# A change to a kernel

A Trainium2 kernel in raw Bass. Each change is traced through the code before it is run; then its result is given, and at the end why.

## The inputs

From the reference program:

~~~python
kernel_name = 'mk_adaln_attn_ffn_d1_seqx_r8_05dfe0'
~~~

The reference program's inputs, by name, type and shape:

~~~text
x: float32 [32, 128, 128]
cond_512: float32 [32, 64]
L0_cond_weight: float32 [128, 128]
L0_cond_bias: float32 [128]
L0_cond_affine_w: float32 [128, 64]
L0_cond_affine_b: float32 [128]
L0_attn_W_in: float32 [128, 128]
L0_attn_b_in: float32 [128]
L0_attn_W_out: float32 [128, 128]
L0_attn_b_out: float32 [128]
L0_attn_decay: float32 []
L0_attn_mix: float32 []
L0_cond2_k_aff_w: float32 [128, 64]
L0_cond2_k_aff_b: float32 [128]
L0_cond2_k_w: float32 [128, 128]
L0_cond2_k_b: float32 [128]
L0_cond2_o_aff_w: float32 [128, 64]
L0_cond2_o_aff_b: float32 [128]
L0_cond2_o_w: float32 [128, 128]
L0_cond2_o_b: float32 [128]
L0_ffn_gate_w: float32 [128, 8]
L0_ffn_w1: float32 [8, 128, 512]
L0_ffn_b1: float32 [8, 512]
L0_ffn_w2: float32 [8, 512, 128]
L0_ffn_b2: float32 [8, 128]
~~~

## The kernel

This version passes the check below. Parts that the changes do not touch are left out, as marked.

~~~python
from contextlib import ExitStack
import concourse.bass as bass
from concourse import mybir
F32 = mybir.dt.float32
U32 = mybir.dt.uint32
ALU = mybir.AluOpType
ACT = mybir.ActivationFunctionType
AX = mybir.AxisListType.X
P = 128
CLAMP = 256.0
EPS = 1e-8
def adaln_attn_ffn(
    nc, x, cond, cw, c_bias, c_affw, c_affb, w_in, b_in, w_out, b_out, decay, mix,
    k_affw, k_affb, k_w, k_b, o_affw, o_affb, o_w, o_b, gate_w, w1, b1, w2, b2, out,
):
    B, L, C = x.shape
    WD = cond.shape[1]
    NE, _, F = w1.shape
    H, D = 16, C // 16
    assert L == P and C == P and D == 8
    G = 4
    GT = G * L
    NG = B // G
    NO = H // 2 + 1
    WRAP = H // 2
    UW = WRAP + H
    NLO = 3
    KQ = 4
    NCH = H // KQ
    FK = F // P
    T = B * L
    CAP = T + P
    NS = (T + NE * (P - 1)) // P
    RW = 2 * C + 2
    CZ, CX, CWT, CID = 0, C, 2 * C, 2 * C + 1
    SKIP = 2 * T
    xg = x.rearrange("(g k) t c -> g t k c", k=G)
    out_rows = out.rearrange("b t c -> (b t) c")
    rows_dram = nc.dram_tensor("expert_rows", (NE * CAP + P, RW), F32, kind="Internal").ap()
    with ExitStack() as ctx:
        def sb(name, shape, dt=F32):
            return ctx.enter_context(nc.sbuf_tensor(name, shape, dt))
        def sem(name):
            return ctx.enter_context(nc.semaphore(name))
        bank = [ctx.enter_context(nc.psum_tensor(f"bank{i}", [P, 512], F32)) for i in range(6)]
        ps_e = ctx.enter_context(nc.psum_tensor("ps_e", [P, H, G, H], F32))
        ps_a, ps_b, ps_av, ps_c, ps_d, ps_l = bank
# ... lines 48 to 51 left out
        lower = sb("lower", [P, P])
        ones = sb("ones", [P, P])
# ... lines 54 to 60 left out
        matsT = sb("matsT", [P, 5, P])
# ... lines 62 to 65 left out
        vec = sb("vec", [P, 8])
        scal = sb("scal", [P, 4])
        decayt = sb("decayt", [P, L])
        mods = sb("mods", [P, 3, 2, B])
        styles, demod = mods[:, :, 0, :], mods[:, :, 1, :]
        mod_a = [sb(f"mod_a{p}", [P, 2, 2, G]) for p in range(2)]
# ... lines 72 to 78 left out
        gatew = sb("gatew", [P, NE])
# ... lines 80 to 83 left out
        x_in = [sb(f"x_in{p}", [P, G, C]) for p in range(2)]
        xT = sb("xT", [P, GT])
        xm = sb("xm", [P, GT])
        yaff = sb("yaff", [P, GT])
        ypad = sb("ypad", [P, G, L + 1])
        ymix = sb("ymix", [P, GT])
        inp = sb("inp", [P, GT])
        hT = sb("hT", [P, GT])
        stT = sb("stT", [P, GT])
        x2T = sb("x2T", [P, GT])
        x2tok = sb("x2tok", [P, B, C])
        x2s = sb("x2s", [P, GT])
        kxT = sb("kxT", [P, GT])
        kext = [sb(f"kext{p}", [P, G, 2 * C]) for p in range(2)]
        qk = sb("qk", [P, NO, G, C])
        U = sb("U", [P, NO, G, UW])
        mx = sb("mx", [P, 3, G * H])
        sc = sb("sc", [P, H, G, H])
        e3 = sb("e3", [P, KQ, G, H])
        esum = sb("esum", [P, G * H])
        rinv = sb("rinv", [P, G * H])
        av = [sb(f"av{c}", [P, KQ, GT]) for c in range(H // KQ)]
        att = sb("att", [P, GT])
        attT = sb("attT", [P, GT])
        zT = sb("zT", [P, GT])
        rows = [sb(f"rows{p}", [P, G, RW]) for p in range(2)]
        lmax = sb("lmax", [P, G])
        ld = sb("ld", [P, G, NE])
        le = sb("le", [P, G, NE])
        lsum = sb("lsum", [P, G])
# ... lines 114 to 116 left out
        onehot = sb("onehot", [P, G + 1, NE])
        rank = sb("rank", [P, G, NE])
        mine = sb("mine", [P, G, NE])
        posf = sb("posf", [P, G])
        pos = [sb(f"pos{p}", [P, G], U32) for p in range(2)]
        base = sb("base", [P, NE])
# ... lines 123 to 158 left out
        s_xT_ps = sem("xT_ps")
        s_xT_sb = sem("xT_sb")
        s_xm_sb = sem("xm_sb")
        s_y_ps = sem("y_ps")
        s_y_aff = sem("y_aff")
        s_y_clip = sem("y_clip")
        s_y_mix = sem("y_mix")
        s_inp_sb = sem("inp_sb")
        s_h_ps = sem("h_ps")
        s_h_sb = sem("h_sb")
        s_st_sb = sem("st_sb")
        s_o_ps = sem("o_ps")
        s_x2_sb = sem("x2_sb")
        s_x2t_ps = sem("x2t_ps")
        s_x2tok_sb = sem("x2tok_sb")
        s_x2s_sb = sem("x2s_sb")
        s_kx_ps = sem("kx_ps")
        s_kxT_sb = sem("kxT_sb")
        s_kt_ps = sem("kt_ps")
        s_kext_sb = sem("kext_sb")
        s_qk_sb = sem("qk_sb")
        s_qkhi_sb = sem("qkhi_sb")
        s_ulo_sb = sem("ulo_sb")
        s_mod_a = sem("mod_a")
        s_mod_c = sem("mod_c")
        s_e3_sb = sem("e3_sb")
        s_av3_sb = sem("av3_sb")
        s_u_sb = sem("u_sb")
        s_u_wrap = sem("u_wrap")
        s_m_part = sem("m_part")
        s_m_sb = sem("m_sb")
        s_sc_sb = sem("sc_sb")
        s_e_sb = sem("e_sb")
        s_esum_sb = sem("esum_sb")
        s_rinv_sb = sem("rinv_sb")
        s_av_sb = sem("av_sb")
        s_av_ps = sem("av_ps")
        s_att_sb = sem("att_sb")
        s_at_ps = sem("at_ps")
        s_attT_sb = sem("attT_sb")
        s_z_ps = sem("z_ps")
        s_zT_sb = sem("zT_sb")
        s_zt_ps = sem("zt_ps")
        s_z_rows = sem("z_rows")
        s_lg_ps = sem("lg_ps")
        s_lmax_sb = sem("lmax_sb")
        s_ld_sb = sem("ld_sb")
        s_le_sb = sem("le_sb")
        s_lsum_sb = sem("lsum_sb")
# ... lines 208 to 210 left out
        s_oh_sb = sem("oh_sb")
        s_rank_ps = sem("rank_ps")
        s_rank_sb = sem("rank_sb")
        s_mine_sb = sem("mine_sb")
        s_posf_sb = sem("posf_sb")
        s_pos_sb = sem("pos_sb")
        s_rows_free = sem("rows_free")
        s_base_sb = sem("base_sb")
# ... lines 219 to 239 left out
        def due(n):
            return not isinstance(n, int) or n > 0
        def tiles(ap):
            return ap.rearrange("p (k t) -> p k t", k=G)
        def per_batch(table):
            return table.unsqueeze(2).to_broadcast([P, G, L])
# ... lines 246 to 251 left out
        def run_steps(eng, step):
            step(0, 0, True, True, False, False)
            step(1, 1, True, True, True, False)
            with eng.Fori(0, (NG - 4) // 2) as i:
                for u in range(2):
                    step(i * 2 + (2 + u), u, True, True, True, True)
            step(NG - 2, 0, True, True, True, True)
            step(NG - 1, 1, False, True, True, True)
            step(NG, 0, False, False, True, True)
            step(NG + 1, 1, False, False, False, True)
# ... lines 262 to 319 left out
        def _(gp):
# ... lines 321 to 340 left out
            def products(dst, o0, o1, kx):
                n = o1 - o0
                q = bass.AP(tensor=kx, offset=0, ap=[[G * 2 * C, P], [0, n], [2 * C, G], [1, C]])
                qo = bass.AP(tensor=kx, offset=o0 * D, ap=[[G * 2 * C, P], [D, n], [2 * C, G], [1, C]])
                return gp.tensor_tensor(dst, q, qo, ALU.mult)
            def modulations(g, u):
                gp.tensor_copy(mod_a[u][:, :, :, :], mods[:, 0:2, :, bass.ds(g * G, G)]).then_inc(s_mod_a, 1)
            modulations(0, 0)
            def step(s, u, do_h, do_a, do_b, do_c, do_d):
                ga, gb, gc, gd = s, s - 1, s - 2, s - 3
                if do_h:
                    modulations(s + 1, 1 - u)
                if do_c:
                    gp.tensor_copy(mod_c[u][:, :, :], mods[:, 2, :, bass.ds(gc * G, G)]).then_inc(s_mod_c, 1)
                if do_d:
                    gp.wait_ge(s_x2_rows, gd + 1)
                    gp.wait_ge(s_z_rows, gd + 1)
                    gp.wait_ge(s_pos_sb, gd + 1)
                    gp.nop(nofuse=True)
                    for k in range(G):
                        gp.indirect_dma_start(rows_dram[:, :], bass.IndirectOffsetOnAxis(ap=pos[1 - u][:, k:k + 1], axis=0),
                                              rows[1 - u][:, k, :], None).then_inc(scat[1 - u], 16)
                if do_a:
                    gp.wait_ge(s_x2_sb, ga + 1)
                    gp.tensor_tensor(tiles(x2s[:, :]), tiles(x2T[:, :]), per_batch(mod_a[u][:, 1, 0, :]), ALU.mult).then_inc(s_x2s_sb, 1)
                if do_b:
                    c = NCH - 1
                    kx = kext[1 - u]
                    gp.wait_ge(s_e3_sb, gb + 1)
                    if due(gb * NCH - 1):
                        gp.wait_ge(s_av_ps, gb * NCH - 1)
                    ec = e3[:, :, :, :].rearrange("p o k h -> p (o k h)").unsqueeze(2).to_broadcast([P, KQ * G * H, D])
                    vo = bass.AP(tensor=kx, offset=c * KQ * D, ap=[[G * 2 * C, P], [D, KQ], [2 * C, G], [1, C]])
                    gp.tensor_tensor(av[c][:, :, :].rearrange("p o (kh d) -> p (o kh) d", d=D), ec, vo, ALU.mult).then_inc(s_av3_sb, 1)
                if do_d:
                    gp.wait_ge(scat[1 - u], (gd + u + 1) * (8 * G))
                    gp.nop(nofuse=True)
                    gp.sem_inc(s_rows_free, 1)
                if do_a:
                    gp.wait_ge(s_kext_sb, ga + 1)
                    if due(ga):
                        gp.wait_ge(s_u_sb, ga)
                    products(qk[:, NLO:NO, :, :], NLO, NO, kext[u]).then_inc(s_qkhi_sb, 1)
            step(0, 0, True, True, False, False, False)
            step(1, 1, True, True, True, False, False)
            step(2, 0, True, True, True, True, False)
            with gp.Fori(0, (NG - 4) // 2) as i:
                step(i * 2 + 3, 1, True, True, True, True, True)
                step(i * 2 + 4, 0, True, True, True, True, True)
            step(NG - 1, 1, False, True, True, True, True)
            step(NG, 0, False, False, True, True, True)
            step(NG + 1, 1, False, False, False, True, True)
            step(NG + 2, 0, False, False, False, False, True)
            def send(i, u, n):
                gp.wait_ge(s_orow_sb, i + 1)
                gp.wait_ge(s_oid_sb, i + 1)
                gp.nop(nofuse=True)
                gp.indirect_dma_start(out_rows, bass.IndirectOffsetOnAxis(ap=oid[u][:, 0:1], axis=0), orow[u], None,
                                      bounds_check=T - 1, oob_is_err=False).then_inc(o_out[u], 16)
            with gp.Fori(0, NS // 3) as i:
                for u in range(3):
# ... lines 402 to 405 left out
        def _(pe):
            mm = nc.tensor.matmul
            def transpose4(dst, src):
                for k in range(G):
                    last = nc.tensor.transpose(dst[:, k * P:(k + 1) * P], src(k), ident[:, :])
                return last
# ... lines 412 to 424 left out
            for j in range(3):
                last = mm(ps_l[:, j * B:(j + 1) * B], sqT[:, j, :], styles2[:, j, :], start=True, stop=True)
            last.then_inc(s_dem_ps, 1)
            pe.wait_ge(s_gate_ld, 16)
            def value_sums(g, c):
                if c == NCH - 1:
                    pe.wait_ge(s_av3_sb, g + 1)
                else:
                    pe.wait_ge(s_av_sb, g * (NCH - 1) + (c + 1))
                if c == 0 and due(g):
                    pe.wait_ge(s_att_sb, g)
                for o in range(KQ):
                    last = mm(ps_av[:, :], ident[:, :], av[c][:, o, :], start=c == 0 and o == 0, stop=c == NCH - 2 and o == KQ - 1)
                last.then_inc(s_av_ps, 1)
            def head_turn(g, u):
                pe.wait_ge(x_ld[u], (g - u) * 8 + 16)
                if due(g):
                    pe.wait_ge(s_kext_sb, g)
                transpose4(ps_a, lambda k: x_in[u][:, k, :]).then_inc(s_xT_ps, 1)
            def head_product(g):
                pe.wait_ge(s_xm_sb, g + 1)
                mm(ps_b[:, :], matsT[:, 0, :], xm[:, :], start=True, stop=True).then_inc(s_y_ps, 1)
            head_turn(0, 0)
            head_product(0)
            def step(s, u, do_h, do_a, do_b, do_c):
                ga, gb, gc = s, s - 1, s - 2
                if do_a:
                    pe.wait_ge(s_inp_sb, ga + 1)
                    mm(ps_a[:, :], matsT[:, 1, :], inp[:, :], start=True, stop=True).then_inc(s_h_ps, 1)
                if do_c:
                    pe.wait_ge(s_att_sb, gc + 1)
                    transpose4(ps_c, lambda k: att[:, k * P:(k + 1) * P]).then_inc(s_at_ps, 1)
                if do_a:
                    pe.wait_ge(s_st_sb, ga + 1)
                    mm(ps_b[:, :], matsT[:, 2, :], stT[:, :], start=True, stop=True).then_inc(s_o_ps, 1)
                if do_c:
                    pe.wait_ge(s_attT_sb, gc + 1)
                    mm(ps_d[:, :], matsT[:, 4, :], attT[:, :], start=True, stop=True).then_inc(s_z_ps, 1)
                if do_a:
                    pe.wait_ge(s_x2_sb, ga + 1)
                    transpose4(ps_a, lambda k: x2T[:, k * P:(k + 1) * P]).then_inc(s_x2t_ps, 1)
                    pe.wait_ge(s_x2s_sb, ga + 1)
                    mm(ps_b[:, :], matsT[:, 3, :], x2s[:, :], start=True, stop=True).then_inc(s_kx_ps, 1)
                if do_c:
                    pe.wait_ge(s_zT_sb, gc + 1)
                    for k in range(G):
                        last = mm(ps_l[:, k * NE:(k + 1) * NE], zT[:, k * P:(k + 1) * P], gatew[:, :], start=True, stop=True)
                    last.then_inc(s_lg_ps, 1)
                    transpose4(ps_c, lambda k: zT[:, k * P:(k + 1) * P]).then_inc(s_zt_ps, 1)
                if do_b:
                    value_sums(gb, 0)
                if do_a:
                    pe.wait_ge(s_kxT_sb, ga + 1)
                    transpose4(ps_a, lambda k: kxT[:, k * P:(k + 1) * P]).then_inc(s_kt_ps, 1)
                if do_c:
                    pe.wait_ge(s_oh_sb, gc + 1)
                    oh = onehot[:, :, :].rearrange("p k e -> p (k e)")
                    mm(ps_l[:, 64:64 + (G + 1) * NE], lower[:, :], oh, start=True, stop=False)
                    for k in range(1, G + 1):
                        last = mm(ps_l[:, 64 + k * NE:64 + (G + 1) * NE], ones[:, :], oh[:, 0:(G + 1 - k) * NE], start=False, stop=k == G)
                    last.then_inc(s_rank_ps, 1)
                if do_h:
                    head_turn(s + 1, 1 - u)
                if do_b:
                    value_sums(gb, 1)
                if do_h:
                    head_product(s + 1)
                if do_b:
                    value_sums(gb, 3)
                    value_sums(gb, 2)
# ... lines 495 to 523 left out
            def down_expert(q, u):
                return table_entry(0, q * 3 + u, mybir.EngineType.PE, NE - 1)
# ... lines 526 to 555 left out
        def _(act):
# ... lines 557 to 577 left out
            def affine4(dst, src, scales, bias):
                for k in range(G):
                    last = a(dst[:, k * P:(k + 1) * P], src[:, k * P:(k + 1) * P], ACT.Identity,
                             scale=scales[:, k:k + 1], bias=bias)
                return last
            act.preload_act_table(ACT.Exp)
            act.wait_ge(s_setup_done, 1)
            def head_copies(g, u):
                act.wait_ge(s_mod_a, g + 1)
                act.wait_ge(s_xT_ps, g + 1)
                affine4(xm, ps_a, mod_a[u][:, 0, 0, :], 0.0).then_inc(s_xm_sb, 1)
                if due(g):
                    act.wait_ge(s_x2_sb, g)
                a(xT[:, :], ps_a[:, :], ACT.Copy).then_inc(s_xT_sb, 1)
            def head_demod(g, u):
                act.wait_ge(s_y_ps, g + 1)
                affine4(yaff, ps_b, mod_a[u][:, 0, 1, :], vec[:, 3:4]).then_inc(s_y_aff, 1)
            head_copies(0, 0)
            head_demod(0, 0)
            def step(s, u, do_h, do_a, do_b, do_c):
                ga, gb, gc = s, s - 1, s - 2
                if do_a:
                    act.wait_ge(s_y_clip, ga + 1)
                    a(tiles(ymix[:, :]), ypad[:, :, 1:L + 1], ACT.Copy, scale=scal[:, 1:2]).then_inc(s_y_mix, 1)
                if do_c:
                    act.wait_ge(s_rows_free, gc + 1)
                    a(rows[u][:, :, CX:CX + C], x2tok[:, bass.ds(gc * G, G), :], ACT.Copy)
                    a(rows[u][:, :, CID:CID + 1], tokid[:, bass.ds(gc * G, G)].unsqueeze(2), ACT.Copy).then_inc(s_x2_rows, 1)
                if do_a:
                    act.wait_ge(s_h_ps, ga + 1)
                    a(hT[:, :], ps_a[:, :], ACT.Relu, bias=vec[:, 4:5]).then_inc(s_h_sb, 1)
                if do_c:
                    act.wait_ge(s_mod_c, gc + 1)
                    act.wait_ge(s_at_ps, gc + 1)
                    affine4(attT, ps_c, mod_c[u][:, 0, :], 0.0).then_inc(s_attT_sb, 1)
                if do_b:
                    act.wait_ge(s_sc_sb, gb + 1)
                    a(ps_e[:, :, :, :], sc[:, :, :, :], ACT.Exp, scale=float(D) ** -0.5).then_inc(s_e_sb, 1)
                    a(e3[:, :, :, :], sc[:, H - KQ:H, :, :], ACT.Exp, scale=float(D) ** -0.5).then_inc(s_e3_sb, 1)
                if do_c:
                    act.wait_ge(s_z_ps, gc + 1)
                    affine4(zT, ps_d, mod_c[u][:, 1, :], vec[:, 7:8]).then_inc(s_zT_sb, 1)
                if do_a:
                    act.wait_ge(s_x2t_ps, ga + 1)
                    a(x2tok[:, bass.ds(ga * G, G), :], tiles(ps_a[:, :]), ACT.Copy).then_inc(s_x2tok_sb, 1)
                    act.wait_ge(s_kx_ps, ga + 1)
                    affine4(kxT, ps_b, mod_a[u][:, 1, 1, :], vec[:, 6:7]).then_inc(s_kxT_sb, 1)
                if do_c:
                    act.wait_ge(s_zt_ps, gc + 1)
                    a(rows[u][:, :, CZ:CZ + C], tiles(ps_c[:, :]), ACT.Copy).then_inc(s_z_rows, 1)
                    act.wait_ge(s_ld_sb, gc + 1)
                    a(le[:, :, :], ld[:, :, :], ACT.Exp).then_inc(s_le_sb, 1)
                if do_a:
                    act.wait_ge(s_kt_ps, ga + 1)
                    for r in range(2):
                        last = a(kext[u][:, :, r * C:(r + 1) * C], tiles(ps_a[:, :]), ACT.Copy)
                    last.then_inc(s_kext_sb, 1)
                if do_h:
                    head_copies(s + 1, 1 - u)
                    head_demod(s + 1, 1 - u)
            run_steps(act, step)
            def z_copy(q, u):
                act.wait_ge(s_zt2_ps, q * 3 + (u + 1))
                a(zt[u][:, :], ps_z, ACT.Copy).then_inc(s_zt2_sb, 1)
            def gelu(q, u):
                act.wait_ge(s_hb_sb, q * 3 + (u + 1))
                a(hg[u], hb[u], ACT.Gelu).then_inc(s_hg_sb, 1)
# ... lines 645 to 674 left out
        def _(dve):
# ... lines 676 to 699 left out
            tt(demod, inv[:, :, :], newt[:, :, :], ALU.mult).then_inc(s_setup_done, 1)
            def shifted(o1):
                return bass.AP(tensor=U, offset=o1 * G * UW + WRAP - o1,
                               ap=[[NO * G * UW, P], [G * UW - 1, H - NO], [UW, G], [1, H]])
            def heads(ap):
                return ap.rearrange("p (k h) -> p k h", k=G)
            def step(s, u, do_h, do_a, do_b, do_c):
                ga, gb, gc = s, s - 1, s - 2
                kx = kext[1 - u]
                if do_b:
                    dve.wait_ge(s_kext_sb, gb + 1)
                    q = bass.AP(tensor=kx, offset=0, ap=[[G * 2 * C, P], [0, NLO], [2 * C, G], [1, C]])
                    qo = bass.AP(tensor=kx, offset=0, ap=[[G * 2 * C, P], [D, NLO], [2 * C, G], [1, C]])
                    tt(qk[:, 0:NLO, :, :], q, qo, ALU.mult).then_inc(s_qk_sb, 1)
                    dve.wait_ge(s_qk_sb, gb + 1)
                    v.reduce_sum(U[:, 0:NLO, :, WRAP:UW], qk[:, 0:NLO, :, :].rearrange("p o k (h d) -> p (o k) h d", d=D), AX).then_inc(s_ulo_sb, 1)
                if do_a:
                    dve.wait_ge(s_y_aff, ga + 1)
                    ts(ypad[:, :, 1:L + 1], tiles(yaff[:, :]), CLAMP, -CLAMP, ALU.min, ALU.max).then_inc(s_y_clip, 1)
                if do_b:
                    dve.wait_ge(s_qkhi_sb, gb + 1)
                    v.reduce_sum(U[:, NLO:NO, :, WRAP:UW], qk[:, NLO:NO, :, :].rearrange("p o k (h d) -> p (o k) h d", d=D), AX).then_inc(s_u_sb, 1)
                if do_a:
                    dve.wait_ge(s_y_mix, ga + 1)
                    v.scalar_tensor_tensor(tiles(inp[:, :]), ypad[:, :, 0:L], scal[:, 2:3], tiles(ymix[:, :]),
                                           ALU.mult, ALU.add).then_inc(s_inp_sb, 1)
                if do_c:
                    dve.wait_ge(s_av_ps, (gc + 1) * NCH)
                    dve.wait_ge(s_rinv_sb, gc + 1)
                    tt(att[:, :].rearrange("p (h d) -> p h d", d=D), ps_av[:, :].rearrange("p (h d) -> p h d", d=D),
                       rinv[:, :].unsqueeze(2).to_broadcast([P, G * H, D]), ALU.mult).then_inc(s_att_sb, 1)
                if do_b:
                    dve.wait_ge(s_u_sb, gb + 1)
                    v.tensor_copy(U[:, 1:WRAP, :, 0:WRAP], U[:, 1:WRAP, :, H:UW]).then_inc(s_u_wrap, 1)
                    v.reduce_max(heads(mx[:, 0, :]), U[:, :, :, WRAP:UW].rearrange("p o k h -> p k h o"), AX)
                    dve.wait_ge(s_u_wrap, gb + 1)
                    v.reduce_max(heads(mx[:, 1, :]), shifted(1).rearrange("p o k h -> p k h o"), AX).then_inc(s_m_part, 1)
                    dve.wait_ge(s_m_part, gb + 1)
                    tt(mx[:, 2, :], mx[:, 0, :], mx[:, 1, :], ALU.max).then_inc(s_m_sb, 1)
                if do_a:
                    dve.wait_ge(s_h_sb, ga + 1)
                    for k in range(G):
                        last = v.tensor_tensor_scan(stT[:, k * L:(k + 1) * L], decayt[:, :], hT[:, k * L:(k + 1) * L], 0.0,
                                                    ALU.mult, ALU.add)
                    last.then_inc(s_st_sb, 1)
                if do_b:
                    dve.wait_ge(s_m_sb, gb + 1)
                    if due(gb):
                        dve.wait_ge(s_e3_sb, gb)
                    m = heads(mx[:, 2, :]).unsqueeze(1)
                    tt(sc[:, 0:NO, :, :], U[:, :, :, WRAP:UW], m.to_broadcast([P, NO, G, H]), ALU.subtract)
                    tt(sc[:, NO:H, :, :][:, ::-1, :, :], shifted(1), m.to_broadcast([P, H - NO, G, H]), ALU.subtract).then_inc(s_sc_sb, 1)
                if do_a:
                    dve.wait_ge(s_o_ps, ga + 1)
                    v.scalar_tensor_tensor(x2T[:, :], ps_b[:, :], vec[:, 5:6], xT[:, :], ALU.add, ALU.add).then_inc(s_x2_sb, 1)
                def value_products(c):
                    back = (3, 2, 0)[c]
                    if due(gb * NCH - back):
                        dve.wait_ge(s_av_ps, gb * NCH - back)
                    ec = ps_e[:, c * KQ:(c + 1) * KQ, :, :].rearrange("p o k h -> p (o k h)").unsqueeze(2).to_broadcast([P, KQ * G * H, D])
                    vo = bass.AP(tensor=kx, offset=c * KQ * D, ap=[[G * 2 * C, P], [D, KQ], [2 * C, G], [1, C]])
                    tt(av[c][:, :, :].rearrange("p o (kh d) -> p (o kh) d", d=D), ec, vo, ALU.mult).then_inc(s_av_sb, 1)
                if do_b:
                    dve.wait_ge(s_e_sb, gb + 1)
                    value_products(0)
                    v.reduce_sum(heads(esum[:, :]), ps_e[:, :, :, :].rearrange("p o k h -> p k h o"), AX).then_inc(s_esum_sb, 1)
                if do_c:
                    dve.wait_ge(s_lg_ps, gc + 1)
                    lg = ps_l[:, 0:G * NE].rearrange("p (k e) -> p k e", k=G)
                    v.reduce_max(lmax[:, :], lg, AX).then_inc(s_lmax_sb, 1)
                    dve.wait_ge(s_lmax_sb, gc + 1)
                    tt(ld[:, :, :], lg, lmax[:, :].unsqueeze(2).to_broadcast([P, G, NE]), ALU.subtract).then_inc(s_ld_sb, 1)
                    dve.wait_ge(s_ld_sb, gc + 1)
                    ts(hit[:, :, :], ld[:, :, :], 0.0, -float(2 * NE), ALU.is_equal, ALU.mult).then_inc(s_hit_sb, 1)
                    dve.wait_ge(s_hit_sb, gc + 1)
                    tt(score[:, :, :], hit[:, :, :], iota_e[:, :, :], ALU.add).then_inc(s_score_sb, 1)
                    dve.wait_ge(s_score_sb, gc + 1)
                    v.tensor_reduce(smin[:, :], score[:, :, :], AX, ALU.min).then_inc(s_smin_sb, 1)
                    dve.wait_ge(s_smin_sb, gc + 1)
                    tt(onehot[:, 0:G, :], score[:, :, :], smin[:, :].unsqueeze(2).to_broadcast([P, G, NE]), ALU.is_equal).then_inc(s_oh_sb, 1)
                if do_b:
                    value_products(1)
                    dve.wait_ge(s_esum_sb, gb + 1)
                    v.reciprocal(rinv[:, :], esum[:, :]).then_inc(s_rinv_sb, 1)
                    value_products(2)
                if do_c:
                    dve.wait_ge(s_le_sb, gc + 1)
                    v.reduce_sum(lsum[:, :], le[:, :, :], AX).then_inc(s_lsum_sb, 1)
                    dve.wait_ge(s_rank_ps, gc + 1)
                    rk = ps_l[:, 64:64 + G * NE].rearrange("p (k e) -> p k e", k=G)
                    dve.wait_ge(s_base_sb, gc + 1)
                    tt(rank[:, :, :], rk, base[:, :].unsqueeze(1).to_broadcast([P, G, NE]), ALU.add).then_inc(s_rank_sb, 1)
                    dve.wait_ge(s_rank_sb, gc + 1)
                    tt(mine[:, :, :], rank[:, :, :], onehot[:, 0:G, :], ALU.mult).then_inc(s_mine_sb, 1)
                    tt(base[:, :], base[:, :], ps_l[:, 64 + G * NE:64 + (G + 1) * NE], ALU.add).then_inc(s_base_sb, 1)
                    dve.wait_ge(s_mine_sb, gc + 1)
                    v.reduce_sum(posf[:, :], mine[:, :, :], AX).then_inc(s_posf_sb, 1)
                    dve.wait_ge(s_lsum_sb, gc + 1)
                    dve.wait_ge(s_rows_free, gc + 1)
                    v.reciprocal(rows[u][:, :, CWT:CWT + 1], lsum[:, :].unsqueeze(2))
                    dve.wait_ge(s_posf_sb, gc + 1)
                    v.tensor_copy(pos[u][:, :], posf[:, :]).then_inc(s_pos_sb, 1)
            run_steps(dve, step)
            dve.wait_ge(s_base_sb, NG + 1)
            v.tensor_copy(tail_row[:, :], base[:, :]).then_inc(s_tail_row, 1)
            then(tt(cnt[:, :], base[:, :], ecap[:, :], ALU.subtract))
            then(tt(more[:, :, :], cnt[:, :].unsqueeze(2).to_broadcast([P, NE, B]), iota_k[:, :, :], ALU.is_gt))
# ... lines 807 to 853 left out
_INS = ['x', 'cond_512', 'L0_cond_weight', 'L0_cond_bias', 'L0_cond_affine_w', 'L0_cond_affine_b', 'L0_attn_W_in',
# ... lines 855 to 857 left out
def kernel(**inputs):
# ... lines 859 to 863 left out
    for name in _INS:
# ... lines 865 to 867 left out
        args.append(nc.dram_tensor(f"in_{name}_dram", a.shape, mybir.dt.from_np(a.dtype), kind="ExternalInput").ap())
    shape = tuple(inputs['x'].shape)
    args.append(nc.dram_tensor("out_0_dram", shape, mybir.dt.float32, kind="ExternalOutput").ap())
# ... lines 871 to 874 left out
~~~

## The check

Each version is built for the chip and then run in the instruction-level simulator with its race detector on. The run must end, and the outputs must be finite and agree with the reference within bounds. A version can fail by a data race, a semaphore race, a deadlock, NaN or inf, wrong values, a read of memory that it has not written, or a refusal by the build. The simulator fills memory that was never written with NaN and refuses most reads of bytes that still belong to an earlier tile.

## Change 1, to the kernel above

~~~diff
--- before.py
+++ after.py
@@ -250,15 +250,16 @@
             return nc.values_load(tail_row[0:1, ex:ex + 1], engines=(engine,), min_val=ex * CAP, max_val=ex * CAP + T,
                                   skip_runtime_bounds_check_because="an expert has no more rows than there are tokens")
         def run_steps(eng, step):
-            step(0, 0, True, True, False, False)
-            step(1, 1, True, True, True, False)
+            step(0, 0, True, True, False, False, False)
+            step(1, 1, True, True, True, False, False)
+            step(2, 0, True, True, True, True, False)
             with eng.Fori(0, (NG - 4) // 2) as i:
-                for u in range(2):
-                    step(i * 2 + (2 + u), u, True, True, True, True)
-            step(NG - 2, 0, True, True, True, True)
-            step(NG - 1, 1, False, True, True, True)
-            step(NG, 0, False, False, True, True)
-            step(NG + 1, 1, False, False, False, True)
+                step(i * 2 + 3, 1, True, True, True, True, True)
+                step(i * 2 + 4, 0, True, True, True, True, True)
+            step(NG - 1, 1, False, True, True, True, True)
+            step(NG, 0, False, False, True, True, True)
+            step(NG + 1, 1, False, False, False, True, True)
+            step(NG + 2, 0, False, False, False, False, True)
         block = ctx.enter_context(nc.Block())
         @block.sync
         def _(sp):
@@ -352,6 +353,9 @@
                     modulations(s + 1, 1 - u)
                 if do_c:
                     gp.tensor_copy(mod_c[u][:, :, :], mods[:, 2, :, bass.ds(gc * G, G)]).then_inc(s_mod_c, 1)
+                if do_a:
+                    gp.wait_ge(s_x2_sb, ga + 1)
+                    gp.tensor_tensor(tiles(x2s[:, :]), tiles(x2T[:, :]), per_batch(mod_a[u][:, 1, 0, :]), ALU.mult).then_inc(s_x2s_sb, 1)
                 if do_d:
                     gp.wait_ge(s_x2_rows, gd + 1)
                     gp.wait_ge(s_z_rows, gd + 1)
@@ -360,9 +364,6 @@
                     for k in range(G):
                         gp.indirect_dma_start(rows_dram[:, :], bass.IndirectOffsetOnAxis(ap=pos[1 - u][:, k:k + 1], axis=0),
                                               rows[1 - u][:, k, :], None).then_inc(scat[1 - u], 16)
-                if do_a:
-                    gp.wait_ge(s_x2_sb, ga + 1)
-                    gp.tensor_tensor(tiles(x2s[:, :]), tiles(x2T[:, :]), per_batch(mod_a[u][:, 1, 0, :]), ALU.mult).then_inc(s_x2s_sb, 1)
                 if do_b:
                     c = NCH - 1
                     kx = kext[1 - u]
@@ -381,16 +382,7 @@
                     if due(ga):
                         gp.wait_ge(s_u_sb, ga)
                     products(qk[:, NLO:NO, :, :], NLO, NO, kext[u]).then_inc(s_qkhi_sb, 1)
-            step(0, 0, True, True, False, False, False)
-            step(1, 1, True, True, True, False, False)
-            step(2, 0, True, True, True, True, False)
-            with gp.Fori(0, (NG - 4) // 2) as i:
-                step(i * 2 + 3, 1, True, True, True, True, True)
-                step(i * 2 + 4, 0, True, True, True, True, True)
-            step(NG - 1, 1, False, True, True, True, True)
-            step(NG, 0, False, False, True, True, True)
-            step(NG + 1, 1, False, False, False, True, True)
-            step(NG + 2, 0, False, False, False, False, True)
+            run_steps(gp, step)
             def send(i, u, n):
                 gp.wait_ge(s_orow_sb, i + 1)
                 gp.wait_ge(s_oid_sb, i + 1)
@@ -426,45 +418,71 @@
                 last = mm(ps_l[:, j * B:(j + 1) * B], sqT[:, j, :], styles2[:, j, :], start=True, stop=True)
             last.then_inc(s_dem_ps, 1)
             pe.wait_ge(s_gate_ld, 16)
-            def value_sums(g, c):
+            def value_sums(g, c, offsets=range(KQ)):
                 if c == NCH - 1:
                     pe.wait_ge(s_av3_sb, g + 1)
                 else:
                     pe.wait_ge(s_av_sb, g * (NCH - 1) + (c + 1))
                 if c == 0 and due(g):
                     pe.wait_ge(s_att_sb, g)
-                for o in range(KQ):
+                for o in offsets:
                     last = mm(ps_av[:, :], ident[:, :], av[c][:, o, :], start=c == 0 and o == 0, stop=c == NCH - 2 and o == KQ - 1)
-                last.then_inc(s_av_ps, 1)
+                if o == KQ - 1:
+                    last.then_inc(s_av_ps, 1)
             def head_turn(g, u):
                 pe.wait_ge(x_ld[u], (g - u) * 8 + 16)
-                if due(g):
-                    pe.wait_ge(s_kext_sb, g)
-                transpose4(ps_a, lambda k: x_in[u][:, k, :]).then_inc(s_xT_ps, 1)
+                transpose4(ps_d, lambda k: x_in[u][:, k, :]).then_inc(s_xT_ps, 1)
             def head_product(g):
                 pe.wait_ge(s_xm_sb, g + 1)
                 mm(ps_b[:, :], matsT[:, 0, :], xm[:, :], start=True, stop=True).then_inc(s_y_ps, 1)
             head_turn(0, 0)
             head_product(0)
-            def step(s, u, do_h, do_a, do_b, do_c):
-                ga, gb, gc = s, s - 1, s - 2
+            def step(s, u, do_h, do_a, do_b, do_c, do_d):
+                ga, gb, gc, gd = s, s - 1, s - 2, s - 3
                 if do_a:
                     pe.wait_ge(s_inp_sb, ga + 1)
+                    if due(ga):
+                        pe.wait_ge(s_kext_sb, ga)
                     mm(ps_a[:, :], matsT[:, 1, :], inp[:, :], start=True, stop=True).then_inc(s_h_ps, 1)
-                if do_c:
-                    pe.wait_ge(s_att_sb, gc + 1)
-                    transpose4(ps_c, lambda k: att[:, k * P:(k + 1) * P]).then_inc(s_at_ps, 1)
+                if do_d:
+                    pe.wait_ge(s_oh_sb, gd + 1)
+                    oh = onehot[:, :, :].rearrange("p k e -> p (k e)")
+                    mm(ps_l[:, 64:64 + (G + 1) * NE], lower[:, :], oh, start=True, stop=False)
+                    for k in range(1, G + 1):
+                        last = mm(ps_l[:, 64 + k * NE:64 + (G + 1) * NE], ones[:, :], oh[:, 0:(G + 1 - k) * NE], start=False, stop=k == G)
+                    last.then_inc(s_rank_ps, 1)
+                if do_c:
+                    value_sums(gc, 2, range(0, KQ // 2))
                 if do_a:
                     pe.wait_ge(s_st_sb, ga + 1)
                     mm(ps_b[:, :], matsT[:, 2, :], stT[:, :], start=True, stop=True).then_inc(s_o_ps, 1)
                 if do_c:
+                    value_sums(gc, 2, range(KQ // 2, KQ))
+                if do_a:
+                    pe.wait_ge(s_x2_sb, ga + 1)
+                    transpose4(ps_a, lambda k: x2T[:, k * P:(k + 1) * P]).then_inc(s_x2t_ps, 1)
+                if do_h:
+                    head_turn(s + 1, 1 - u)
+                if do_a:
+                    pe.wait_ge(s_x2s_sb, ga + 1)
+                    mm(ps_b[:, :], matsT[:, 3, :], x2s[:, :], start=True, stop=True).then_inc(s_kx_ps, 1)
+                if do_c:
+                    pe.wait_ge(s_att_sb, gc + 1)
+                    if due(gc):
+                        pe.wait_ge(s_z_rows, gc)
+                    transpose4(ps_c, lambda k: att[:, k * P:(k + 1) * P]).then_inc(s_at_ps, 1)
+                if do_a:
+                    pe.wait_ge(s_kxT_sb, ga + 1)
+                    transpose4(ps_a, lambda k: kxT[:, k * P:(k + 1) * P]).then_inc(s_kt_ps, 1)
+                if do_h:
+                    head_product(s + 1)
+                if do_b:
+                    value_sums(gb, 0)
+                if do_c:
                     pe.wait_ge(s_attT_sb, gc + 1)
                     mm(ps_d[:, :], matsT[:, 4, :], attT[:, :], start=True, stop=True).then_inc(s_z_ps, 1)
-                if do_a:
-                    pe.wait_ge(s_x2_sb, ga + 1)
-                    transpose4(ps_a, lambda k: x2T[:, k * P:(k + 1) * P]).then_inc(s_x2t_ps, 1)
-                    pe.wait_ge(s_x2s_sb, ga + 1)
-                    mm(ps_b[:, :], matsT[:, 3, :], x2s[:, :], start=True, stop=True).then_inc(s_kx_ps, 1)
+                if do_b:
+                    value_sums(gb, 1)
                 if do_c:
                     pe.wait_ge(s_zT_sb, gc + 1)
                     for k in range(G):
@@ -472,26 +490,7 @@
                     last.then_inc(s_lg_ps, 1)
                     transpose4(ps_c, lambda k: zT[:, k * P:(k + 1) * P]).then_inc(s_zt_ps, 1)
                 if do_b:
-                    value_sums(gb, 0)
-                if do_a:
-                    pe.wait_ge(s_kxT_sb, ga + 1)
-                    transpose4(ps_a, lambda k: kxT[:, k * P:(k + 1) * P]).then_inc(s_kt_ps, 1)
-                if do_c:
-                    pe.wait_ge(s_oh_sb, gc + 1)
-                    oh = onehot[:, :, :].rearrange("p k e -> p (k e)")
-                    mm(ps_l[:, 64:64 + (G + 1) * NE], lower[:, :], oh, start=True, stop=False)
-                    for k in range(1, G + 1):
-                        last = mm(ps_l[:, 64 + k * NE:64 + (G + 1) * NE], ones[:, :], oh[:, 0:(G + 1 - k) * NE], start=False, stop=k == G)
-                    last.then_inc(s_rank_ps, 1)
-                if do_h:
-                    head_turn(s + 1, 1 - u)
-                if do_b:
-                    value_sums(gb, 1)
-                if do_h:
-                    head_product(s + 1)
-                if do_b:
                     value_sums(gb, 3)
-                    value_sums(gb, 2)
             run_steps(pe, step)
             pe.wait_ge(s_tab_sb, 1)
             pe.wait_ge(s_exp_ld, 64)
@@ -585,56 +584,56 @@
             def head_copies(g, u):
                 act.wait_ge(s_mod_a, g + 1)
                 act.wait_ge(s_xT_ps, g + 1)
-                affine4(xm, ps_a, mod_a[u][:, 0, 0, :], 0.0).then_inc(s_xm_sb, 1)
+                affine4(xm, ps_d, mod_a[u][:, 0, 0, :], 0.0).then_inc(s_xm_sb, 1)
                 if due(g):
                     act.wait_ge(s_x2_sb, g)
-                a(xT[:, :], ps_a[:, :], ACT.Copy).then_inc(s_xT_sb, 1)
+                a(xT[:, :], ps_d[:, :], ACT.Copy).then_inc(s_xT_sb, 1)
             def head_demod(g, u):
                 act.wait_ge(s_y_ps, g + 1)
                 affine4(yaff, ps_b, mod_a[u][:, 0, 1, :], vec[:, 3:4]).then_inc(s_y_aff, 1)
             head_copies(0, 0)
             head_demod(0, 0)
-            def step(s, u, do_h, do_a, do_b, do_c):
+            def step(s, u, do_h, do_a, do_b, do_c, do_d):
                 ga, gb, gc = s, s - 1, s - 2
                 if do_a:
                     act.wait_ge(s_y_clip, ga + 1)
                     a(tiles(ymix[:, :]), ypad[:, :, 1:L + 1], ACT.Copy, scale=scal[:, 1:2]).then_inc(s_y_mix, 1)
+                    act.wait_ge(s_h_ps, ga + 1)
+                    a(hT[:, :], ps_a[:, :], ACT.Relu, bias=vec[:, 4:5]).then_inc(s_h_sb, 1)
                 if do_c:
                     act.wait_ge(s_rows_free, gc + 1)
                     a(rows[u][:, :, CX:CX + C], x2tok[:, bass.ds(gc * G, G), :], ACT.Copy)
                     a(rows[u][:, :, CID:CID + 1], tokid[:, bass.ds(gc * G, G)].unsqueeze(2), ACT.Copy).then_inc(s_x2_rows, 1)
                 if do_a:
-                    act.wait_ge(s_h_ps, ga + 1)
-                    a(hT[:, :], ps_a[:, :], ACT.Relu, bias=vec[:, 4:5]).then_inc(s_h_sb, 1)
+                    act.wait_ge(s_x2t_ps, ga + 1)
+                    a(x2tok[:, bass.ds(ga * G, G), :], tiles(ps_a[:, :]), ACT.Copy).then_inc(s_x2tok_sb, 1)
+                if do_b:
+                    act.wait_ge(s_sc_sb, gb + 1)
+                    a(ps_e[:, :, :, :], sc[:, :, :, :], ACT.Exp, scale=float(D) ** -0.5).then_inc(s_e_sb, 1)
+                    a(e3[:, :, :, :], sc[:, H - KQ:H, :, :], ACT.Exp, scale=float(D) ** -0.5).then_inc(s_e3_sb, 1)
+                if do_a:
+                    act.wait_ge(s_kx_ps, ga + 1)
+                    affine4(kxT, ps_b, mod_a[u][:, 1, 1, :], vec[:, 6:7]).then_inc(s_kxT_sb, 1)
+                if do_h:
+                    head_copies(s + 1, 1 - u)
+                if do_a:
+                    act.wait_ge(s_kt_ps, ga + 1)
+                    for r in range(2):
+                        last = a(kext[u][:, :, r * C:(r + 1) * C], tiles(ps_a[:, :]), ACT.Copy)
+                    last.then_inc(s_kext_sb, 1)
                 if do_c:
                     act.wait_ge(s_mod_c, gc + 1)
                     act.wait_ge(s_at_ps, gc + 1)
                     affine4(attT, ps_c, mod_c[u][:, 0, :], 0.0).then_inc(s_attT_sb, 1)
-                if do_b:
-                    act.wait_ge(s_sc_sb, gb + 1)
-                    a(ps_e[:, :, :, :], sc[:, :, :, :], ACT.Exp, scale=float(D) ** -0.5).then_inc(s_e_sb, 1)
-                    a(e3[:, :, :, :], sc[:, H - KQ:H, :, :], ACT.Exp, scale=float(D) ** -0.5).then_inc(s_e3_sb, 1)
+                if do_h:
+                    head_demod(s + 1, 1 - u)
                 if do_c:
                     act.wait_ge(s_z_ps, gc + 1)
                     affine4(zT, ps_d, mod_c[u][:, 1, :], vec[:, 7:8]).then_inc(s_zT_sb, 1)
-                if do_a:
-                    act.wait_ge(s_x2t_ps, ga + 1)
-                    a(x2tok[:, bass.ds(ga * G, G), :], tiles(ps_a[:, :]), ACT.Copy).then_inc(s_x2tok_sb, 1)
-                    act.wait_ge(s_kx_ps, ga + 1)
-                    affine4(kxT, ps_b, mod_a[u][:, 1, 1, :], vec[:, 6:7]).then_inc(s_kxT_sb, 1)
-                if do_c:
                     act.wait_ge(s_zt_ps, gc + 1)
                     a(rows[u][:, :, CZ:CZ + C], tiles(ps_c[:, :]), ACT.Copy).then_inc(s_z_rows, 1)
                     act.wait_ge(s_ld_sb, gc + 1)
                     a(le[:, :, :], ld[:, :, :], ACT.Exp).then_inc(s_le_sb, 1)
-                if do_a:
-                    act.wait_ge(s_kt_ps, ga + 1)
-                    for r in range(2):
-                        last = a(kext[u][:, :, r * C:(r + 1) * C], tiles(ps_a[:, :]), ACT.Copy)
-                    last.then_inc(s_kext_sb, 1)
-                if do_h:
-                    head_copies(s + 1, 1 - u)
-                    head_demod(s + 1, 1 - u)
             run_steps(act, step)
             def z_copy(q, u):
                 act.wait_ge(s_zt2_ps, q * 3 + (u + 1))
@@ -703,55 +702,9 @@
                                ap=[[NO * G * UW, P], [G * UW - 1, H - NO], [UW, G], [1, H]])
             def heads(ap):
                 return ap.rearrange("p (k h) -> p k h", k=G)
-            def step(s, u, do_h, do_a, do_b, do_c):
-                ga, gb, gc = s, s - 1, s - 2
+            def step(s, u, do_h, do_a, do_b, do_c, do_d):
+                ga, gb, gc, gd = s, s - 1, s - 2, s - 3
                 kx = kext[1 - u]
-                if do_b:
-                    dve.wait_ge(s_kext_sb, gb + 1)
-                    q = bass.AP(tensor=kx, offset=0, ap=[[G * 2 * C, P], [0, NLO], [2 * C, G], [1, C]])
-                    qo = bass.AP(tensor=kx, offset=0, ap=[[G * 2 * C, P], [D, NLO], [2 * C, G], [1, C]])
-                    tt(qk[:, 0:NLO, :, :], q, qo, ALU.mult).then_inc(s_qk_sb, 1)
-                    dve.wait_ge(s_qk_sb, gb + 1)
-                    v.reduce_sum(U[:, 0:NLO, :, WRAP:UW], qk[:, 0:NLO, :, :].rearrange("p o k (h d) -> p (o k) h d", d=D), AX).then_inc(s_ulo_sb, 1)
-                if do_a:
-                    dve.wait_ge(s_y_aff, ga + 1)
-                    ts(ypad[:, :, 1:L + 1], tiles(yaff[:, :]), CLAMP, -CLAMP, ALU.min, ALU.max).then_inc(s_y_clip, 1)
-                if do_b:
-                    dve.wait_ge(s_qkhi_sb, gb + 1)
-                    v.reduce_sum(U[:, NLO:NO, :, WRAP:UW], qk[:, NLO:NO, :, :].rearrange("p o k (h d) -> p (o k) h d", d=D), AX).then_inc(s_u_sb, 1)
-                if do_a:
-                    dve.wait_ge(s_y_mix, ga + 1)
-                    v.scalar_tensor_tensor(tiles(inp[:, :]), ypad[:, :, 0:L], scal[:, 2:3], tiles(ymix[:, :]),
-                                           ALU.mult, ALU.add).then_inc(s_inp_sb, 1)
-                if do_c:
-                    dve.wait_ge(s_av_ps, (gc + 1) * NCH)
-                    dve.wait_ge(s_rinv_sb, gc + 1)
-                    tt(att[:, :].rearrange("p (h d) -> p h d", d=D), ps_av[:, :].rearrange("p (h d) -> p h d", d=D),
-                       rinv[:, :].unsqueeze(2).to_broadcast([P, G * H, D]), ALU.mult).then_inc(s_att_sb, 1)
-                if do_b:
-                    dve.wait_ge(s_u_sb, gb + 1)
-                    v.tensor_copy(U[:, 1:WRAP, :, 0:WRAP], U[:, 1:WRAP, :, H:UW]).then_inc(s_u_wrap, 1)
-                    v.reduce_max(heads(mx[:, 0, :]), U[:, :, :, WRAP:UW].rearrange("p o k h -> p k h o"), AX)
-                    dve.wait_ge(s_u_wrap, gb + 1)
-                    v.reduce_max(heads(mx[:, 1, :]), shifted(1).rearrange("p o k h -> p k h o"), AX).then_inc(s_m_part, 1)
-                    dve.wait_ge(s_m_part, gb + 1)
-                    tt(mx[:, 2, :], mx[:, 0, :], mx[:, 1, :], ALU.max).then_inc(s_m_sb, 1)
-                if do_a:
-                    dve.wait_ge(s_h_sb, ga + 1)
-                    for k in range(G):
-                        last = v.tensor_tensor_scan(stT[:, k * L:(k + 1) * L], decayt[:, :], hT[:, k * L:(k + 1) * L], 0.0,
-                                                    ALU.mult, ALU.add)
-                    last.then_inc(s_st_sb, 1)
-                if do_b:
-                    dve.wait_ge(s_m_sb, gb + 1)
-                    if due(gb):
-                        dve.wait_ge(s_e3_sb, gb)
-                    m = heads(mx[:, 2, :]).unsqueeze(1)
-                    tt(sc[:, 0:NO, :, :], U[:, :, :, WRAP:UW], m.to_broadcast([P, NO, G, H]), ALU.subtract)
-                    tt(sc[:, NO:H, :, :][:, ::-1, :, :], shifted(1), m.to_broadcast([P, H - NO, G, H]), ALU.subtract).then_inc(s_sc_sb, 1)
-                if do_a:
-                    dve.wait_ge(s_o_ps, ga + 1)
-                    v.scalar_tensor_tensor(x2T[:, :], ps_b[:, :], vec[:, 5:6], xT[:, :], ALU.add, ALU.add).then_inc(s_x2_sb, 1)
                 def value_products(c):
                     back = (3, 2, 0)[c]
                     if due(gb * NCH - back):
@@ -760,9 +713,77 @@
                     vo = bass.AP(tensor=kx, offset=c * KQ * D, ap=[[G * 2 * C, P], [D, KQ], [2 * C, G], [1, C]])
                     tt(av[c][:, :, :].rearrange("p o (kh d) -> p (o kh) d", d=D), ec, vo, ALU.mult).then_inc(s_av_sb, 1)
                 if do_b:
+                    dve.wait_ge(s_kext_sb, gb + 1)
+                    q = bass.AP(tensor=kx, offset=0, ap=[[G * 2 * C, P], [0, NLO], [2 * C, G], [1, C]])
+                    qo = bass.AP(tensor=kx, offset=0, ap=[[G * 2 * C, P], [D, NLO], [2 * C, G], [1, C]])
+                    tt(qk[:, 0:NLO, :, :], q, qo, ALU.mult).then_inc(s_qk_sb, 1)
+                if do_a:
+                    dve.wait_ge(s_y_aff, ga + 1)
+                    ts(ypad[:, :, 1:L + 1], tiles(yaff[:, :]), CLAMP, -CLAMP, ALU.min, ALU.max).then_inc(s_y_clip, 1)
+                if do_b:
+                    dve.wait_ge(s_qk_sb, gb + 1)
+                    v.reduce_sum(U[:, 0:NLO, :, WRAP:UW], qk[:, 0:NLO, :, :].rearrange("p o k (h d) -> p (o k) h d", d=D), AX).then_inc(s_ulo_sb, 1)
+                if do_a:
+                    dve.wait_ge(s_y_mix, ga + 1)
+                    v.scalar_tensor_tensor(tiles(inp[:, :]), ypad[:, :, 0:L], scal[:, 2:3], tiles(ymix[:, :]),
+                                           ALU.mult, ALU.add).then_inc(s_inp_sb, 1)
+                if do_b:
+                    dve.wait_ge(s_qkhi_sb, gb + 1)
+                    v.reduce_sum(U[:, NLO:NO, :, WRAP:UW], qk[:, NLO:NO, :, :].rearrange("p o k (h d) -> p (o k) h d", d=D), AX).then_inc(s_u_sb, 1)
+                if do_a:
+                    dve.wait_ge(s_h_sb, ga + 1)
+                    for k in range(G):
+                        last = v.tensor_tensor_scan(stT[:, k * L:(k + 1) * L], decayt[:, :], hT[:, k * L:(k + 1) * L], 0.0,
+                                                    ALU.mult, ALU.add)
+                    last.then_inc(s_st_sb, 1)
+                if do_b:
+                    dve.wait_ge(s_u_sb, gb + 1)
+                    v.tensor_copy(U[:, 1:WRAP, :, 0:WRAP], U[:, 1:WRAP, :, H:UW]).then_inc(s_u_wrap, 1)
+                    v.reduce_max(heads(mx[:, 0, :]), U[:, :, :, WRAP:UW].rearrange("p o k h -> p k h o"), AX)
+                    dve.wait_ge(s_u_wrap, gb + 1)
+                    v.reduce_max(heads(mx[:, 1, :]), shifted(1).rearrange("p o k h -> p k h o"), AX).then_inc(s_m_part, 1)
+                if do_a:
+                    dve.wait_ge(s_o_ps, ga + 1)
+                    v.scalar_tensor_tensor(x2T[:, :], ps_b[:, :], vec[:, 5:6], xT[:, :], ALU.add, ALU.add).then_inc(s_x2_sb, 1)
+                if do_b:
+                    dve.wait_ge(s_m_part, gb + 1)
+                    tt(mx[:, 2, :], mx[:, 0, :], mx[:, 1, :], ALU.max).then_inc(s_m_sb, 1)
+                    dve.wait_ge(s_m_sb, gb + 1)
+                    if due(gb):
+                        dve.wait_ge(s_e3_sb, gb)
+                    m = heads(mx[:, 2, :]).unsqueeze(1)
+                    tt(sc[:, 0:NO, :, :], U[:, :, :, WRAP:UW], m.to_broadcast([P, NO, G, H]), ALU.subtract)
+                    tt(sc[:, NO:H, :, :][:, ::-1, :, :], shifted(1), m.to_broadcast([P, H - NO, G, H]), ALU.subtract).then_inc(s_sc_sb, 1)
+                if do_c:
+                    dve.wait_ge(s_av_ps, (gc + 1) * NCH)
+                    dve.wait_ge(s_rinv_sb, gc + 1)
+                    tt(att[:, :].rearrange("p (h d) -> p h d", d=D), ps_av[:, :].rearrange("p (h d) -> p h d", d=D),
+                       rinv[:, :].unsqueeze(2).to_broadcast([P, G * H, D]), ALU.mult).then_inc(s_att_sb, 1)
+                if do_d:
+                    dve.wait_ge(s_le_sb, gd + 1)
+                    v.reduce_sum(lsum[:, :], le[:, :, :], AX).then_inc(s_lsum_sb, 1)
+                    dve.wait_ge(s_rank_ps, gd + 1)
+                    rk = ps_l[:, 64:64 + G * NE].rearrange("p (k e) -> p k e", k=G)
+                    dve.wait_ge(s_base_sb, gd + 1)
+                    tt(rank[:, :, :], rk, base[:, :].unsqueeze(1).to_broadcast([P, G, NE]), ALU.add).then_inc(s_rank_sb, 1)
+                    dve.wait_ge(s_rank_sb, gd + 1)
+                    tt(mine[:, :, :], rank[:, :, :], onehot[:, 0:G, :], ALU.mult).then_inc(s_mine_sb, 1)
+                    tt(base[:, :], base[:, :], ps_l[:, 64 + G * NE:64 + (G + 1) * NE], ALU.add).then_inc(s_base_sb, 1)
+                    dve.wait_ge(s_mine_sb, gd + 1)
+                    v.reduce_sum(posf[:, :], mine[:, :, :], AX).then_inc(s_posf_sb, 1)
+                    dve.wait_ge(s_lsum_sb, gd + 1)
+                    dve.wait_ge(s_rows_free, gd + 1)
+                    v.reciprocal(rows[1 - u][:, :, CWT:CWT + 1], lsum[:, :].unsqueeze(2))
+                    dve.wait_ge(s_posf_sb, gd + 1)
+                    v.tensor_copy(pos[1 - u][:, :], posf[:, :]).then_inc(s_pos_sb, 1)
+                if do_b:
                     dve.wait_ge(s_e_sb, gb + 1)
                     value_products(0)
                     v.reduce_sum(heads(esum[:, :]), ps_e[:, :, :, :].rearrange("p o k h -> p k h o"), AX).then_inc(s_esum_sb, 1)
+                    value_products(1)
+                    dve.wait_ge(s_esum_sb, gb + 1)
+                    v.reciprocal(rinv[:, :], esum[:, :]).then_inc(s_rinv_sb, 1)
+                    value_products(2)
                 if do_c:
                     dve.wait_ge(s_lg_ps, gc + 1)
                     lg = ps_l[:, 0:G * NE].rearrange("p (k e) -> p k e", k=G)
@@ -777,28 +798,6 @@
                     v.tensor_reduce(smin[:, :], score[:, :, :], AX, ALU.min).then_inc(s_smin_sb, 1)
                     dve.wait_ge(s_smin_sb, gc + 1)
                     tt(onehot[:, 0:G, :], score[:, :, :], smin[:, :].unsqueeze(2).to_broadcast([P, G, NE]), ALU.is_equal).then_inc(s_oh_sb, 1)
-                if do_b:
-                    value_products(1)
-                    dve.wait_ge(s_esum_sb, gb + 1)
-                    v.reciprocal(rinv[:, :], esum[:, :]).then_inc(s_rinv_sb, 1)
-                    value_products(2)
-                if do_c:
-                    dve.wait_ge(s_le_sb, gc + 1)
-                    v.reduce_sum(lsum[:, :], le[:, :, :], AX).then_inc(s_lsum_sb, 1)
-                    dve.wait_ge(s_rank_ps, gc + 1)
-                    rk = ps_l[:, 64:64 + G * NE].rearrange("p (k e) -> p k e", k=G)
-                    dve.wait_ge(s_base_sb, gc + 1)
-                    tt(rank[:, :, :], rk, base[:, :].unsqueeze(1).to_broadcast([P, G, NE]), ALU.add).then_inc(s_rank_sb, 1)
-                    dve.wait_ge(s_rank_sb, gc + 1)
-                    tt(mine[:, :, :], rank[:, :, :], onehot[:, 0:G, :], ALU.mult).then_inc(s_mine_sb, 1)
-                    tt(base[:, :], base[:, :], ps_l[:, 64 + G * NE:64 + (G + 1) * NE], ALU.add).then_inc(s_base_sb, 1)
-                    dve.wait_ge(s_mine_sb, gc + 1)
-                    v.reduce_sum(posf[:, :], mine[:, :, :], AX).then_inc(s_posf_sb, 1)
-                    dve.wait_ge(s_lsum_sb, gc + 1)
-                    dve.wait_ge(s_rows_free, gc + 1)
-                    v.reciprocal(rows[u][:, :, CWT:CWT + 1], lsum[:, :].unsqueeze(2))
-                    dve.wait_ge(s_posf_sb, gc + 1)
-                    v.tensor_copy(pos[u][:, :], posf[:, :]).then_inc(s_pos_sb, 1)
             run_steps(dve, step)
             dve.wait_ge(s_base_sb, NG + 1)
             v.tensor_copy(tail_row[:, :], base[:, :]).then_inc(s_tail_row, 1)
~~~

### Trace

1. Hunks, in order.
- `run_steps`: gains `do_d`, peels steps 0–2, adds step NG+2.
- GpSimd: the `x2s` product (`s_x2_sb`, `s_x2s_sb`) moves ahead of the scatter; the schedule becomes `run_steps`.
- PE `value_sums`: takes `offsets`; `s_av_ps` rises only at `o == KQ - 1`.
- PE `head_turn`: writes `ps_d` instead of `ps_a`; the `s_kext_sb` wait moves to the h matmul.
- PE step: rank matmuls (`ps_l` from column 64) move to stage d; chunk 2 moves to stage c; `ps_c` gains a wait on `s_z_rows`.
- ACT: `head_copies` reads `ps_d`; step reordered.
- DVE: reordered; the rank block moves to stage d with `rows[1 - u]`, `pos[1 - u]`.

2. `s_av_ps` count. PE still issues chunks 0, 1, 3, 2 per group, chunk 2 now in the next step. The values are 4g+1, 4g+2, 4g+3, 4g+4. The half `range(0, 2)` ends at o=1 and adds nothing; `range(2, 4)` ends at o=3, increments and carries `stop`. For gb=1, `back = (3, 2, 0)` gives waits 1, 2, 4, which are chunks 0, 1, 2 of group 0. GpSimd's `gb * NCH - 1` = 3 is chunk 3. `att` waits `(gc + 1) * NCH` = 4 for gc=0. All counts match.

3. `ps_d`, now shared. Can `head_turn(s + 1)` overwrite unread data? In step 0 the last reader is the `xT` copy of `head_copies(0, 0)`. PE has waited `s_inp_sb >= 1`, which follows `s_y_mix`, raised by a later ACT instruction. The Trainium skill, "PSUM — Partial Sum Buffer", states that the ScalarE and VectorE queues are strict FIFO and that an increment attached to an engine instruction fires on completion. Step 1 runs the same chain with value 2. From step 3 the last reader is `affine4(zT, ps_d, ...)` of step s-1, and PE waited `s_zT_sb` before that step's logits. The z matmul waits `s_attT_sb >= gc + 1`, and `attT` follows `head_copies` on ACT. Any setup use of `ps_d`, and the reload of `x_in`, lie in lines left out.

4. `ps_a`, `ps_b`, `ps_c`, `ps_av`.
- The h matmul waits `s_kext_sb >= ga`. The `x2T` transpose waits `s_x2_sb`, downstream of `s_h_sb`. The `kxT` transpose waits `s_kxT_sb`, after the `x2tok` copy.
- `head_product` waits `s_xm_sb`, after the `kxT` read of `ps_b`. The kx matmul waits `s_x2s_sb`, downstream of the DVE read.
- The `att` transpose is covered by `pe.wait_ge(s_z_rows, gc)`; the `zT` transpose by `s_zT_sb`.
- `value_sums(gb, 0)` waits `s_att_sb >= gb`, the read of group gb-1.

Every write has its wait.

5. Is there a cycle through `s_rows_free`? Its starting value is left out but follows from the passing code. There ACT step 2 waits for 1 before any scatter. ACT step 3 waits for 2 before raising `s_e3_sb`, while GpSimd's first increment sits behind `s_e3_sb >= 3`. So it starts at 2 or more, and two `rows` slots allow no more than 2. ACT step s therefore needs scatter s-4, finished in GpSimd step s-1. GpSimd step 3 waits `s_pos_sb >= 1` from DVE step 3. That block needs `s_le_sb >= 1` (ACT step 2), `s_rank_ps >= 1` and `s_av_ps >= 8` (early PE step 3). PE's kx matmul needs `s_x2s_sb`, now raised before the scatter wait. `s_av3_sb` and `s_qkhi_sb` are needed only at the end of PE step 3 and in DVE step 4. No cycle forms.

6. Stage-d buffers. Step 3 has u=1 and gd=0, so `rows[0]` and `pos[0]` are the slot ACT filled in step 2 with u=0, and the slot GpSimd scatters. `s_rows_free >= gd + 1` covers scatter gd-2. `le` is rewritten after `s_ld_sb >= gc + 1`, which DVE raises after the `lsum` read. `ld` is rewritten after `s_le_sb >= gd + 1`. `onehot` is rewritten after `s_rank_ps >= gd + 1`. Stage d runs for gd = 0..NG-1, so `s_base_sb` still reaches NG+1. `kext[u]` is rewritten behind `s_kt_ps`, downstream of `s_x2_sb` and `s_x2s_sb`, which follow both engines' value products of step s-1. These all close.

7. `ps_l` (bank 5), rank write. It waits `s_oh_sb >= gd + 1`, the last DVE instruction of step s-1, after the logits reads and the earlier rank reads. Ordered.

8. `ps_l`, logits write against the rank reads of the same step. PE writes `ps_l[:, k * NE:(k + 1) * NE]` for gc late in step s. DVE reads `rk` and `ps_l[:, 64 + G * NE:...]` for gd in that step. What puts the write after those reads? In steps 3 to NG, `value_sums(gb, 1)` precedes the write and waits `s_av_sb >= 3gb + 2`. `value_products(1)` raises that after the stage-d block. With `do_b` true the pair is ordered.

9. Step NG+1 is `step(NG + 1, 1, False, False, False, True, True)`: `do_b` is false, gc=NG-1, gd=NG-2. PE's waits before the logits are:
- `s_oh_sb >= NG-1` and `s_av_sb >= 3NG`, both from DVE step NG;
- `s_att_sb >= NG`, which DVE raises before `if do_d:`;
- `s_z_rows >= NG-1`, from ACT step NG;
- `s_attT_sb` and `s_zT_sb`, from ACT.

ACT's own waits are `s_rows_free >= NG` (scatter NG-3, GpSimd step NG), `s_mod_c` (first GpSimd instruction of the step), `s_at_ps` and `s_z_ps`. None descends from `s_rank_sb`, `s_base_sb` or `s_pos_sb` for gd=NG-2. On the DVE side, the two reads wait `s_rank_ps`, `s_base_sb` and `s_le_sb`; `s_lg_ps >= NG` comes only afterwards. So four PE writes and two DVE reads touch bank 5 on all 128 partitions with no semaphore between them. The columns are disjoint. The Trainium skill, "PSUM — Partial Sum Buffer", states that two engines on one bank and quadrant collide even at different addresses, so guarding must go by bank. In the passing version the rank reads came a step earlier, ahead of `s_att_sb`; that order is lost here.

10. Step NG+2 holds only stage d. The rank write waits `s_oh_sb >= NG`, the reads wait `s_rank_ps >= NG`. No operand changes memory or shape, and no space is added.

11. Weighing. Counts, slots and waits hold through step NG, and no deadlock appears. The missing edge in step NG+1 is absent on every schedule. In time the DVE reads probably finish first, since PE must pass two ACT stages, so the values would likely stay right. A check that tracks only bytes could let disjoint columns through. Bank conflicts count as races here, so the forecast is a data race on `ps_l` between the last logits matmuls and the rank reads of group NG-2.

Verdict before the run: it fails with a data race (chance of passing: 14 in 100).

### Result

The version failed with a data race.

~~~text
PsumBankConflict: PSUM bank conflict (core 0): PE WRITE(bank5) and the earlier DVE READ(bank5) both use PSUM bank 5, partitions 0-31, and nothing orders them: the earlier instruction is DVE instruction #276 and engine PE is only synchronized with DVE instructions through #272.
Prior Instruction I-2577 : DVE TensorTensor out=[dt.float32@base_set:[[8, 128], [1, 8]]] in=[dt.float32@base_set:[[8, 128], [1, 8]], dt.float32@bank5_set+96:[[512, 128], [1, 8]]] op=AluOpType.add  update:S[base_sb]++1
Current Instruction I-1114 :  PE Matmult wait:S[zT_sb]>=8 out=[dt.float32@bank5_set:[[512, 128], [1, 8]]] in=[dt.float32@gatew_set:[[8, 128], [1, 8]], dt.float32@zT_set:[[512, 128], [1, 128]]] start_tensor_calc=True stop_tensor_calc=True tile_size=(128, 128) tile_position=(0, 0) 
~~~

## Trying a fix

Step 9 of the trace found this: in step NG+1 the first logits matmul, behind `zT_sb>=8` (so NG=8), meets the `base` add of group NG-2, DVE #276, reading bank 5 at column 96. PE knows DVE only through #272, apparently the `att` product. The repair owes PE a wait on that add, which follows the `rk` read.

~~~diff
--- before.py
+++ after.py
@@ -486,4 +486,6 @@
                 if do_c:
                     pe.wait_ge(s_zT_sb, gc + 1)
+                    if do_d:
+                        pe.wait_ge(s_base_sb, gd + 2)
                     for k in range(G):
                         last = mm(ps_l[:, k * NE:(k + 1) * NE], zT[:, k * P:(k + 1) * P], gatew[:, :], start=True, stop=True)
~~~

DVE waits `s_base_sb >= gd + 1` before each add, and NG + 1 at the end, so add gd brings gd + 2, with both bank reads done. The next add waits for that count, so no semaphore race arises. That add needs the early rank matmuls of the same PE step, earlier `le` and earlier DVE work, never these logits, so no cycle forms. The remaining risk is a hidden conflict in lines left out. Chance of passing: 90 in 100.

The patched version passed the check.

The run confirms that PE's wait on `s_base_sb` orders bank 5's `rk` and `base` reads before the logits; the patched version was not run on a chip. The patch cures the fault, giving up only overlap in step NG+1, since `value_sums(gb, 1)` already orders earlier steps. "so add gd brings gd + 2" rested on a guess: the waits show at least one increment before the first add, and its line is left out. The pass bears the count out, since with a higher start PE's wait would be met before the add and the conflict would remain.

## Why change 1 failed

The deciding rule is in the Trainium skill, "PSUM — Partial Sum Buffer": two engines that access one bank and quadrant at the same time collide even at disjoint columns. In the original kernel a group's rank reads stood in the previous DVE step, ahead of the `att` multiply, so PE's `s_att_sb` wait covered them. On a chip an overlap would raise `PSUM_COLLISION` and could corrupt the reads; whether the timing overlaps is not run.

The trace in hindsight. Step 9 decided it, and it holds: it found `do_b` false in step NG+1, listed PE's waits, and named bank 5 and the logits matmuls against the two DVE rank reads. The doubt in step 11, "A check that tracks only bytes could let disjoint columns through", is settled: the message names the bank although the columns differ. The patched version's pass supports steps 2 to 8 in the simulator only. Step 11's guess that the reads finish first in time was not run. Step 5 inferred the start of `s_rows_free` from the passing code; step 3 left `ps_d` setup and the `x_in` reload open; step 6 relied on the left-out first increment of `s_base_sb`.

To carry over. When a read of a PSUM bank moves to a later pipeline stage, list for each fill and drain step which waits drop out with the disabled stages, and check that every matmul into the same bank and quadrant is still ordered before or after the read, directly or through other waits, even at disjoint columns.
